# A change to a kernel

A Trainium2 kernel in raw Bass. Each change is traced through the code before it is run; then its result is given, and at the end why.

## The inputs

From the reference program:

~~~python
kernel_name = 'mk_xattn_ffn_d2_seqx_r8_260b86'
~~~

The reference program's inputs, by name, type and shape:

~~~text
x: float32 [4, 256, 256]
ctx_1024: float32 [4, 256, 128]
L0_xattn_in_proj_w: float32 [256, 128]
L0_xattn_conv_w: float32 [256, 4]
L0_xattn_conv_b: float32 [256]
L0_xattn_x_proj_w: float32 [40, 256]
L0_xattn_dt_proj_w: float32 [256, 8]
L0_xattn_dt_proj_b: float32 [256]
L0_xattn_A_log: float32 [256, 16]
L0_xattn_D: float32 [256]
L0_ffn_Wr: float32 [256, 8]
L0_ffn_Wg: float32 [8, 256, 176]
L0_ffn_Wu: float32 [8, 256, 176]
L0_ffn_Wd: float32 [8, 176, 256]
L0_ffn_Sg: float32 [256, 704]
L0_ffn_Su: float32 [256, 704]
L0_ffn_Sd: float32 [704, 256]
L0_ffn_Wsg: float32 [256, 1]
L1_xattn_Wq: float32 [256, 2048]
L1_xattn_Wk: float32 [128, 2048]
L1_xattn_Wv: float32 [128, 2048]
L1_xattn_Wo: float32 [2048, 256]
L1_xattn_gq: float32 [128]
L1_xattn_gk: float32 [128]
L1_ffn_Wg: float32 [16, 256]
L1_ffn_W1: float32 [16, 176, 256]
L1_ffn_W3: float32 [16, 176, 256]
L1_ffn_W2: float32 [16, 256, 176]
L1_ffn_Ws1: float32 [352, 256]
L1_ffn_Ws3: float32 [352, 256]
L1_ffn_Ws2: float32 [256, 352]
~~~

## The kernel

This version passes the check below. Parts that the changes do not touch are left out, as marked.

~~~python
from contextlib import ExitStack
import concourse.bass as bass
from concourse import mybir
P = 128
F32 = mybir.dt.float32
F32R = mybir.dt.float32r
BF16 = mybir.dt.bfloat16
ALU = mybir.AluOpType
ACT = mybir.ActivationFunctionType
AX_X = mybir.AxisListType.X
B, L, DM = 4, 256, 256
T = B * L
NT = T // P
KD = DM // P
HALF = T // 2
TPH = HALF // P
CD = 128
EPS = 1e-5
DI, DS, DC, DR = 256, 16, 4, 8
G = DI // P
LP = L + DC - 1
NBC = 2 * DS
FE = 176
H, HD = 16, 128
HP = 2
NPAIR = H // HP
PC_CONV, PC_CB, PC_DTB, PC_D, PC_A = 0, DC, DC + 1, DC + 2, DC + 3
PC_XP = PC_A + DS
PC_N = PC_XP + DR + NBC
def chunks_of(experts, shared):
    return -(-(experts * FE + shared) // P)
# ... lines 32 to 42 left out
class Shared:
    pass
def product3(pe, out, a, b, first, last):
    pe.matmul(out, a[0], b[0], start=first, stop=False, skip_group_check=True)
    pe.matmul(out, a[0], b[1], start=False, stop=False, skip_group_check=True)
    return pe.matmul(out, a[1], b[0], start=False, stop=last, skip_group_check=True)
def mixer_block(nc, sh, d):
    with ExitStack() as ctx:
        def sb(name, shape, dt=F32):
            return ctx.enter_context(nc.sbuf_tensor("m_" + name, shape, dt))
        def sem(name):
            return ctx.enter_context(nc.semaphore("m_" + name))
        x, ident, bank = sh.x, sh.ident, sh.bank
        w_in = sb("w_in", [P, DI])
        chan = sb("chan", [P, G, PC_N])
        bc_w = sb("bc_w", [P, G, 3 * NBC])
        w_dt = sb("w_dt", [DR, DI])
        sel = sb("sel", [3 * NBC, NBC, P], BF16)
        xpad = sb("xpad", [P, G, B, LP])
        conv = sb("conv", [P, G, T])
        u = sb("u", [P, G, T])
        zs = sb("zs", [P, NT, L])
        zn = sb("zn", [P, NT, L])
        st = sb("st", [P, NT, 6])
        mv = sb("mv", [P, NT, 2])
        vare = sb("vare", [P, NT])
        rstd = sb("rstd", [P, NT])
        bc_hi = sb("bc_hi", [3 * NBC, T], BF16)
        bc_r = sb("bc_r", [3 * NBC, T])
        bc_r2 = sb("bc_r2", [3 * NBC, T])
        bc3 = sb("bc3", [3 * NBC, T], BF16)
        dt_lo = sb("dt_lo", [DR, T])
        an = sb("an", [P, G, DS])
        ae = sb("ae", [P, G, DS])
        dgd = sb("dgd", [P, G, P])
        sp_r = sb("sp_r", [P, G, T])
        sp_e = sb("sp_e", [P, G, T])
        sp_w = sb("sp_w", [P, G, T])
        delta = sb("delta", [P, G, T])
        du = sb("du", [P, G, T])
        b_row = sb("b_row", [P, 2, T])
        da = sb("da", [P, 2, G, B, L])
        dbu = sb("dbu", [P, 2, G, T])
        hst = sb("hst", [P, 2, G, T])
        hc = sb("hc", [P, G, T])
        yz = conv
        ctx_in, w_in_in, chan_in, bc_in, dt_in, x_in, sel_in = (
            sem(n) for n in ("ctx_in", "w_in_in", "chan_in", "bc_in", "dt_in", "x_in", "sel_in"))
        pads, zero_da, xin, xpadded, conv_step, u_ready = (
            sem(n) for n in ("pads", "zero_da", "xin", "xpadded", "conv_step", "u_ready"))
        ln_step, ln_var, ln_rstd, zn_ready, z_ready = (
            sem(n) for n in ("ln_step", "ln_var", "ln_rstd", "zn_ready", "z_ready"))
        bc_psum, dt_psum, bc_step, dt_ready, pre = (
            sem(n) for n in ("bc_psum", "dt_psum", "bc_step", "dt_ready", "pre"))
        sp_act, sp_dve, delta_ready, du_ready, a_exp, a_ready, dg_ready = (
            sem(n) for n in ("sp_act", "sp_dve", "delta_ready", "du_ready", "a_exp", "a_ready", "dg_ready"))
        b_psum, c_psum, b_sb, da_ready, dbu_ready, scanned, hc_ready, y_added, y_final = (
            sem(n) for n in ("b_psum", "c_psum", "b_sb", "da_ready", "dbu_ready", "scanned", "hc_ready",
                             "y_added", "y_final"))
        yz_ready, yT, x_added = (sem(n) for n in ("yz_ready", "yT", "x_added"))
        with nc.Block() as block:
            @block.sync
            def _(sp):
                sp.dma_start(sh.ctxT[:, :], d["ctxT"]).then_inc(ctx_in, 16)
                sp.dma_start(w_in[:, :], d["w_in"]).then_inc(w_in_in, 16)
                sp.dma_start(chan[:, :, :], d["chan"]).then_inc(chan_in, 16)
                for r in range(3):
                    sp.dma_start(bc_w[:, :, r * NBC:(r + 1) * NBC],
                                 d["chan"][:, :, PC_XP + DR:PC_N]).then_inc(bc_in, 16)
                sp.dma_start(x[:, :, :], d["x"].rearrange("(t p) f -> p t f", p=P)).then_inc(x_in, 16)
                sp.dma_start(w_dt[:, :], d["w_dt"]).then_inc(dt_in, 16)
                sp.dma_start(ident[:, :], d["ident"]).then_inc(dt_in, 16)
                sp.dma_start(sel[:, :, :], d["sel"].bitcast(BF16)).then_inc(sel_in, 16)
            @block.tensor
            def _(pe):
                pe.wait_ge(ctx_in, 16)
                pe.wait_ge(w_in_in, 16)
                for g in range(G):
                    for h in range(2):
                        pe.matmul(bank(2 * g + h), w_in[:, g * P:(g + 1) * P],
                                  sh.ctxT[:, h * HALF:(h + 1) * HALF], start=True, stop=True).then_inc(xin, 1)
                pe.wait_ge(u_ready, G)
                pe.wait_ge(bc_in, 48)
                for h in range(2):
                    for g in range(G):
                        mm = pe.matmul(bank(4 + h)[0:3 * NBC, :], bc_w[:, g, :], u[:, g, h * HALF:(h + 1) * HALF],
                                       start=(g == 0), stop=(g == G - 1))
                    mm.then_inc(bc_psum, 1)
                for h in range(2):
                    for g in range(G):
                        mm = pe.matmul(bank(6 + h)[0:DR, :], chan[:, g, PC_XP:PC_XP + DR],
                                       u[:, g, h * HALF:(h + 1) * HALF], start=(g == 0), stop=(g == G - 1))
                    mm.then_inc(dt_psum, 1)
                pe.wait_ge(dt_ready, 2)
                pe.wait_ge(dt_in, 32)
                pe.wait_ge(xpadded, 2 * G)
                for g in range(G):
                    for h in range(2):
                        pe.matmul(bank(2 * g + h), w_dt[:, g * P:(g + 1) * P], dt_lo[:, h * HALF:(h + 1) * HALF],
                                  start=True, stop=True).then_inc(pre, 1)
                pe.wait_ge(dg_ready, 1)
                pe.wait_ge(sp_act, 2 * G)
                for g in range(G):
                    for h in range(2):
                        pe.matmul(bank(2 * g + h), dgd[:, g, :], u[:, g, h * HALF:(h + 1) * HALF],
                                  start=True, stop=False, skip_group_check=True)
                pe.wait_ge(sel_in, 16)
                pe.wait_ge(bc_step, 5)
                def b_rows(n):
                    for h in range(2):
                        mm = pe.matmul(bank(4 + h), sel[:, bass.ds(n, 1), :], bc3[:, h * HALF:(h + 1) * HALF],
                                       start=True, stop=True)
                    mm.then_inc(b_psum, 1)
                def state(n, first=False, last=False):
                    if not first:
                        pe.wait_ge(hc_ready, n * G)
                    for h in range(2):
                        mm = pe.matmul(bank(6 + h), sel[:, bass.ds(n + DS, 1), :], bc3[:, h * HALF:(h + 1) * HALF],
                                       start=True, stop=True)
                    mm.then_inc(c_psum, 1)
                    if not last:
                        pe.wait_ge(b_sb, n + 1)
                        b_rows(n + 1)
                    for g in range(G):
                        pe.wait_ge(hc_ready, n * G + (g + 1))
                        for h in range(2):
                            mm = pe.matmul(bank(2 * g + h), ident[:, :], hc[:, g, h * HALF:(h + 1) * HALF],
                                           start=False, stop=False, skip_group_check=True)
                        mm.then_inc(y_added, 1)
                b_rows(0)
                state(0, first=True)
                with pe.Fori(1, DS - 1) as n:
                    state(n)
                state(DS - 1, last=True)
                for t in range(NT):
                    b, lc = t // 2, t % 2
                    for g in range(G):
                        pe.wait_ge(yz_ready, g + 1)
                        mm = pe.transpose(bank(4 + t // 2)[:, (t % 2) * DM + g * P:(t % 2) * DM + (g + 1) * P],
                                          yz[:, g, b * L + lc * P:b * L + (lc + 1) * P], ident[:, :])
                    mm.then_inc(yT, 1)
            @block.scalar
            def _(act):
                for g in range(G):
                    for h in range(2):
                        act.wait_ge(xin, 2 * g + h + 1)
                        act.activation(xpad[:, g, 2 * h:2 * h + 2, DC - 1:LP],
                                       bank(2 * g + h).rearrange("p (b l) -> p b l", b=2),
                                       ACT.Copy).then_inc(xpadded, 1)
                for g in range(G):
                    act.wait_ge(conv_step, DC * (g + 1))
                    act.activation(u[:, g, :], conv[:, g, :], ACT.Silu, bias=chan[:, g, PC_CB:PC_CB + 1]).then_inc(u_ready, 1)
                act.wait_ge(zn_ready, NT)
                act.activation(zs[:, :, :], zn[:, :, :], ACT.Silu).then_inc(z_ready, 1)
                for h in range(2):
                    act.wait_ge(dt_psum, h + 1)
                    act.activation(dt_lo[:, h * HALF:(h + 1) * HALF], bank(6 + h)[0:DR, :], ACT.Copy).then_inc(dt_ready, 1)
                for g in range(G):
                    act.wait_ge(pre, 2 * g + 2)
                    v = sh.banks(2 * g, 2)
                    bias = chan[:, g, PC_DTB:PC_DTB + 1]
                    act.activation(sp_r[:, g, :], v, ACT.Relu, bias=bias).then_inc(sp_act, 1)
                    act.activation(sp_e[:, g, :], v, ACT.Abs, bias=bias).then_inc(sp_act, 1)
                act.wait_ge(sp_act, 2 * G)
                act.activation(sp_e[:, :, :], sp_e[:, :, :], ACT.Exp, scale=-1.0).then_inc(sp_act, 1)
                act.wait_ge(sp_dve, 1)
                act.activation(delta[:, :, :], sp_w[:, :, :], ACT.Ln).then_inc(sp_act, 1)
                act.activation(ae[:, :, :], chan[:, :, PC_A:PC_A + DS], ACT.Exp).then_inc(a_exp, 1)
                act.wait_ge(a_ready, 1)
                act.wait_ge(delta_ready, 1)
                act.wait_ge(zero_da, 2)
                def state(i, par, first=False):
                    n = i * 2 + par
                    act.wait_ge(b_psum, n + 1)
                    if not first:
                        act.wait_ge(dbu_ready, n * G - G)
                    act.activation(b_row[:, par, :], sh.banks(4, 2), ACT.Copy).then_inc(b_sb, 1)
                    for g in range(G):
                        if not first:
                            act.wait_ge(scanned, n * G - (2 * G - g - 1))
                        act.activation(da[:, par, g, :, 1:L],
                                       delta[:, g, :].rearrange("p (b l) -> p b l", b=B)[:, :, 1:L], ACT.Exp,
                                       scale=an[:, g, bass.ds(n, 1)]).then_inc(da_ready, 1)
                for par in range(2):
                    state(0, par, first=True)
                with act.Fori(1, DS // 2) as i:
                    for par in range(2):
                        state(i, par)
            @block.gpsimd
            def _(pool):
                pool.wait_ge(ln_var, 1)
                pool.tensor_tensor(rstd[:, :], vare[:, :], sh.mhalf[:, 0:NT], ALU.pow).then_inc(ln_rstd, 1)
                pool.wait_ge(du_ready, 1)
                def state(i, par, first=False):
                    n = i * 2 + par
                    pool.wait_ge(b_sb, n + 1)
                    for g in range(G):
                        if not first:
                            pool.wait_ge(scanned, n * G - (2 * G - g - 1))
                        pool.tensor_tensor(dbu[:, par, g, :], du[:, g, :], b_row[:, par, :], ALU.mult).then_inc(dbu_ready, 1)
                for par in range(2):
                    state(0, par, first=True)
                with pool.Fori(1, DS // 2) as i:
                    for par in range(2):
                        state(i, par)
            @block.vector
            def _(dve):
                dve.memset(sh.mhalf[:, :], -0.5).then_inc(pads, 1)
                dve.memset(xpad[:, :, :, 0:DC - 1], 0.0).then_inc(pads, 1)
                for n in range(2):
                    dve.memset(da[:, n, :, :, 0:1], 0.0).then_inc(zero_da, 1)
                dve.wait_ge(x_in, 16)
                for t in range(NT):
                    dve.bn_stats(st[:, t, :], x[:, t, :]).then_inc(ln_step, 1)
                for t in range(NT):
                    dve.wait_ge(ln_step, t + 1)
                    dve.bn_aggr(mv[:, t, :], st[:, t, :]).then_inc(ln_step, 1)
                dve.wait_ge(ln_step, 2 * NT)
                dve.wait_ge(pads, 2)
                dve.tensor_scalar(vare[:, :], mv[:, :, 1], EPS, None, ALU.add).then_inc(ln_var, 1)
                def tap(g, j):
                    src = xpad[:, g, :, j:j + L]
                    out = conv[:, g, :].rearrange("p (b l) -> p b l", b=B)
                    w = chan[:, g, PC_CONV + j:PC_CONV + j + 1]
                    if j == 0:
                        dve.tensor_scalar(out, src, w, None, ALU.mult).then_inc(conv_step, 1)
                    else:
                        dve.wait_ge(conv_step, DC * g + j)
                        dve.scalar_tensor_tensor(out, src, w, out, ALU.mult, ALU.add).then_inc(conv_step, 1)
                dve.wait_ge(chan_in, 16)
                for g in range(G):
                    dve.wait_ge(xpadded, 2 * g + 2)
                    for j in range(DC):
                        tap(g, j)
                dve.wait_ge(ln_rstd, 1)
                for t in range(NT):
                    dve.tensor_scalar(zn[:, t, :], x[:, t, :], mv[:, t, 0:1], rstd[:, t:t + 1],
                                      ALU.subtract, ALU.mult).then_inc(zn_ready, 1)
                dve.wait_ge(dt_in, 32)
                for g in range(G):
                    ins = dve.tensor_scalar(dgd[:, g, :], ident[:, :], chan[:, g, PC_D:PC_D + 1], None, ALU.mult)
                ins.then_inc(dg_ready, 1)
                dve.wait_ge(bc_psum, 2)
                v = sh.banks(4, 2)[0:3 * NBC, :]
                dve.tensor_copy(bc_hi[:, :], v).then_inc(bc_step, 1)
                dve.wait_ge(bc_step, 1)
                dve.tensor_tensor(bc_r[:, :], v, bc_hi[:, :], ALU.subtract).then_inc(bc_step, 1)
                dve.wait_ge(bc_step, 2)
                dve.tensor_copy(bc3[:, :], bc_r[:, :]).then_inc(bc_step, 1)
                dve.wait_ge(bc_step, 3)
                dve.tensor_copy(bc3[0:NBC, :], bc_hi[0:NBC, :]).then_inc(bc_step, 1)
                dve.tensor_tensor(bc3[2 * NBC:3 * NBC, :], bc_r[2 * NBC:3 * NBC, :], bc3[2 * NBC:3 * NBC, :],
                                  ALU.subtract).then_inc(bc_step, 1)
                dve.wait_ge(sp_act, 2 * G + 1)
                dve.tensor_scalar(sp_w[:, :, :], sp_e[:, :, :], 1.0, None, ALU.add).then_inc(sp_dve, 1)
                dve.wait_ge(sp_dve, 1)
                dve.scalar_tensor_tensor(sp_e[:, :, :], sp_w[:, :, :], -1.0, sp_e[:, :, :],
                                         ALU.add, ALU.subtract).then_inc(sp_dve, 1)
                dve.wait_ge(sp_dve, 2)
                dve.tensor_tensor(sp_r[:, :, :], sp_r[:, :, :], sp_e[:, :, :], ALU.subtract).then_inc(sp_dve, 1)
                dve.wait_ge(sp_dve, 3)
                dve.wait_ge(sp_act, 2 * G + 2)
                dve.tensor_tensor(delta[:, :, :], delta[:, :, :], sp_r[:, :, :], ALU.add).then_inc(delta_ready, 1)
                dve.wait_ge(a_exp, 1)
                dve.tensor_scalar(an[:, :, :], ae[:, :, :], -1.0, None, ALU.mult).then_inc(a_ready, 1)
                dve.wait_ge(delta_ready, 1)
                dve.wait_ge(u_ready, G)
                dve.tensor_tensor(du[:, :, :], delta[:, :, :], u[:, :, :], ALU.mult).then_inc(du_ready, 1)
                def states(i, first=False):
                    for par in range(2):
                        n = i * 2 * G
                        for g in range(G):
                            dve.wait_ge(da_ready, n + (par * G + g + 1))
                            dve.wait_ge(dbu_ready, n + (par * G + g + 1))
                            dve.tensor_tensor_scan(hst[:, par, g, :], da[:, par, g, :, :].rearrange("p b l -> p (b l)"),
                                                   dbu[:, par, g, :], 0.0, ALU.mult, ALU.add).then_inc(scanned, 1)
                        dve.wait_ge(c_psum, i * 2 + (par + 1))
                        for g in range(G):
                            dve.wait_ge(scanned, n + (par * G + g + 1))
                            if not (first and par == 0):
                                dve.wait_ge(y_added, n + par * G)
                            dve.tensor_tensor(hc[:, g, :], hst[:, par, g, :], sh.banks(6, 2), ALU.mult).then_inc(hc_ready, 1)
                states(0, first=True)
                with dve.Fori(1, DS // 2) as i:
                    states(i)
                dve.wait_ge(z_ready, 1)
                dve.wait_ge(y_added, G * DS)
                for g in range(G):
                    z = zs[:, :, :].rearrange("p (b g) l -> p b g l", g=G)[:, :, g, :]
                    dve.tensor_tensor(yz[:, g, :].rearrange("p (b l) -> p b l", b=B),
                                      sh.banks(2 * g, 2).rearrange("p (b l) -> p b l", b=B),
                                      z, ALU.mult).then_inc(yz_ready, 1)
                for q in range(NT // 2):
                    dve.wait_ge(yT, 2 * q + 2)
                    xs = x[:, 2 * q:2 * q + 2, :].rearrange("p t f -> p (t f)")
                    dve.tensor_tensor(xs, xs, bank(4 + q), ALU.add).then_inc(x_added, 1)
class NormSems:
    def __init__(self, sem):
        self.step, self.var, self.rstd, self.normed, self.turned, self.hi, self.lo, self.full = (
            sem("n_" + n) for n in ("step", "var", "rstd", "normed", "turned", "hi", "lo", "full"))
def norm_vector(dve, sh, s):
    for h in range(2):
        tiles = range(h * TPH, (h + 1) * TPH)
        for t in tiles:
            dve.bn_stats(sh.st[:, t, :], sh.x[:, t, :]).then_inc(s.step, 1)
        for n, t in enumerate(tiles):
            dve.wait_ge(s.step, 2 * TPH * h + n + 1)
            dve.bn_aggr(sh.mv[:, t, :], sh.st[:, t, :]).then_inc(s.step, 1)
        dve.wait_ge(s.step, 2 * TPH * (h + 1))
        dve.tensor_scalar(sh.vare[:, h * TPH:(h + 1) * TPH], sh.mv[:, h * TPH:(h + 1) * TPH, 1], EPS, None,
                          ALU.add).then_inc(s.var, 1)
    for h in range(2):
        dve.wait_ge(s.rstd, h + 1)
        for t in range(h * TPH, (h + 1) * TPH):
            dve.tensor_scalar(sh.xn[:, t, :], sh.x[:, t, :], sh.mv[:, t, 0:1], sh.rstd[:, t:t + 1],
                              ALU.subtract, ALU.mult).then_inc(s.normed, 1)
def norm_gpsimd(pool, sh, s):
    for h in range(2):
        pool.wait_ge(s.var, h + 1)
        pool.tensor_tensor(sh.rstd[:, h * TPH:(h + 1) * TPH], sh.vare[:, h * TPH:(h + 1) * TPH],
                           sh.mhalf[:, 0:TPH], ALU.pow).then_inc(s.rstd, 1)
def norm_tensor(pe, sh, s):
    for h in range(2):
# ... lines 366 to 371 left out
def turned_view(sh, h):
    return sh.banks(4 + 2 * h, 2).rearrange("p (k t) -> p k t", k=KD)
def norm_scalar(act, sh, s):
    for h in range(2):
        act.wait_ge(s.turned, h + 1)
        act.activation(sh.xT_hi[:, :, h * HALF:(h + 1) * HALF], turned_view(sh, h), ACT.Copy).then_inc(s.hi, 1)
def norm_lo_vector(dve, sh, s, full):
    for h in range(2):
        dve.wait_ge(s.hi, h + 1)
        if full is not None:
            dve.tensor_copy(full[:, :, h * HALF:(h + 1) * HALF], turned_view(sh, h)).then_inc(s.full, 1)
        dve.tensor_tensor(sh.xT_lo[:, :, h * HALF:(h + 1) * HALF], turned_view(sh, h),
                          sh.xT_hi[:, :, h * HALF:(h + 1) * HALF], ALU.subtract).then_inc(s.lo, 1)
GU = 2 * KD * P
WCH = GU + DM
HS = 4
def moe_block(nc, sh, tag, weights, router, scratch, experts, shared, groups, gated, out):
    NC = chunks_of(experts, shared)
    NU = 2 * NC
    ER = experts + (1 if gated else 0)
    E1 = experts + 1
    assert NC % 2 == 1
    with ExitStack() as ctx:
        def sb(name, shape, dt=F32):
            return ctx.enter_context(nc.sbuf_tensor(f"{tag}_{name}", shape, dt))
        def sem(name):
            return ctx.enter_context(nc.semaphore(f"{tag}_{name}"))
        bank, ident, x = sh.bank, sh.ident, sh.x
# ... lines 400 to 436 left out
        def gate_bank(half):
            return bank(4 + 2 * half)
        def up_bank(half):
            return bank(5 + 2 * half)
# ... lines 441 to 447 left out
            def _(sp):
                sp.dma_start(wr[:, :, :], router).then_inc(wr_in, 16)
                for c in range(NC):
                    if c >= 2:
                        sp.wait_ge(dn_lo_s, c - 1)
                    sp.dma_start(raw[:, c % 2, :], weights[c]).then_inc(raw_in[c % 2], 16)
                    if c == 1:
                        sp.wait_ge(cT_ready, 2)
                        sp.dma_start(scratch, cT[:, :]).then_inc(cT_out, 16)
                        sp.wait_ge(cT_out, 16)
                        broadcast(sp, 0)
                    if c >= 1:
                        broadcast(sp, c)
                if out is not None:
                    sp.wait_ge(x_back, NT // 2)
                    for q in range(NT // 2):
                        sp.dma_start(out.rearrange("(t p) f -> p t f", p=P)[:, 2 * q:2 * q + 2, :],
                                     x[:, 2 * q:2 * q + 2, :]).then_inc(stored, 16)
                    sp.wait_ge(stored, 16 * (NT // 2))
# ... lines 467 to 531 left out
                def copies_out():
                    for h in range(2):
                        act.wait_ge(cT_psum, h + 1)
                        act.activation(cT[:, h * HALF:(h + 1) * HALF], bank(1 + h)[0:E1, :], ACT.Copy).then_inc(cT_ready, 1)
# ... lines 536 to 576 left out
            def _(pool):
                norm_gpsimd(pool, sh, s)
                def lo_part(out, whole, hi):
                    return pool.tensor_tensor(out, whole, hi, ALU.subtract)
                pool.wait_ge(gu_hi_s, 1)
                lo_part(gu_lo[:, 0, :], raw[:, 0, 0:GU], gu_hi[:, 0, :]).then_inc(gu_lo_s, 1)
                def chunk(c, par, last=False):
                    if not last:
                        pool.wait_ge(gu_hi_s, c + 2)
                        lo_part(gu_lo[:, (par + 1) % 2, :], raw[:, (par + 1) % 2, 0:GU],
                                gu_hi[:, (par + 1) % 2, :]).then_inc(gu_lo_s, 1)
                    pool.wait_ge(dn_hi_s, c + 1)
                    lo_part(dn_lo[:, par, :], raw[:, par, GU:WCH], dn_hi[:, par, :]).then_inc(dn_lo_s, 1)
                    for half in range(2):
                        pool.wait_ge(h_hi_s, 2 * c + half + 1)
                        hs = 2 * par + half
                        lo_part(h_lo[:, hs, :], hid[:, hs, :], h_hi[:, hs, :]).then_inc(h_lo_s, 1)
                with pool.Fori(0, NC // 2) as i:
                    for par in range(2):
                        chunk(2 * i + par, par)
                chunk(NC - 1, 0, last=True)
# ... lines 598 to 606 left out
                def spread(v, n):
                    return v.unsqueeze(2).to_broadcast([P, NT, n])
# ... lines 609 to 679 left out
QKV = (KD + 2) * HP * HD
WPAIR = QKV + HP * DM
NUA = NPAIR * B
UW = HP * L
def attention_block(nc, sh, d):
    with ExitStack() as ctx:
        def sb(name, shape, dt=F32):
            return ctx.enter_context(nc.sbuf_tensor("a_" + name, shape, dt))
        def sem(name):
            return ctx.enter_context(nc.semaphore("a_" + name))
        bank, ident, x = sh.bank, sh.ident, sh.x
# ... lines 691 to 731 left out
        Q, K, V, QT, KT, OW = (bank(n) for n in (2, 3, 4, 5, 6, 7))
        with nc.Block() as block:
            @block.sync
            def _(sp):
                sp.dma_start(raw[:, 0, :], d["w_pair"][0]).then_inc(raw_in[0], 16)
                sp.dma_start(gq[:, :], d["gq"]).then_inc(g_in, 16)
                sp.dma_start(gk[:, :], d["gk"]).then_inc(g_in, 16)
                sp.dma_start(raw[:, 1, :], d["w_pair"][1]).then_inc(raw_in[1], 16)
                for p in range(2, NPAIR):
                    sp.wait_ge(w_lo_s, p - 1)
                    sp.wait_ge(out_ps, B * (p - 1))
                    sp.dma_start(raw[:, p % 2, :], d["w_pair"][p]).then_inc(raw_in[p % 2], 16)
# ... lines 744 to 899 left out
            def _(pool):
                norm_gpsimd(pool, sh, s)
                pool.wait_ge(w_hi_s, 1)
                pool.tensor_tensor(w_lo[:, 0, :], raw[:, 0, 0:QKV], w_hi[:, 0, :], ALU.subtract).then_inc(w_lo_s, 1)
                pool.wait_ge(c_hi_s, 1)
                pool.tensor_tensor(c_lo[:, :], sh.ctxT[:, :], c_hi[:, :], ALU.subtract).then_inc(c_lo_s, 1)
                def rms(t, n):
                    pool.wait_ge(ms, t + 1)
                    if not (isinstance(t, int) and t < 2):
                        pool.wait_ge(qkn_s, t - 1)
                    pool.tensor_tensor(rr[:, n % 2, :], ss[:, n % 2, :], eps[:, :], ALU.add).then_inc(mse_s, 1)
                    pool.wait_ge(mse_s, t + 1)
                    pool.tensor_tensor(rr[:, n % 2, :], rr[:, n % 2, :], sh.mhalf[:, 0:8], ALU.pow).then_inc(rr_s, 1)
                pool.memset(eps[:, :], EPS).then_inc(eps_s, 1)
                pool.wait_ge(eps_s, 1)
                rms(0, 0)
                rms(1, 1)
                def step(i, n):
                    t = i * ATT_BODY + n
                    static = isinstance(i, int)
                    if static and t > NUA - 3:
                        return
                    rms(t + 2, n + 2)
                    if n % B == 1 and not (static and t > NUA - B):
                        slot = (n // B + 1) % 2
                        pool.wait_ge(w_hi_s, i * 2 + (n // B + 2))
                        pool.tensor_tensor(w_lo[:, slot, :], raw[:, slot, 0:QKV], w_hi[:, slot, :], ALU.subtract)\
                            .then_inc(w_lo_s, 1)
                steps(pool, step)
            @block.vector
            def _(dve):
# ... lines 931 to 947 left out
                def maxima(t, n):
                    for hh in range(HP):
                        dve.wait_ge(sc_ps, HP * t + hh + 1)
                        dve.tensor_reduce(nmax[:, n % 2, 2 * hh:2 * hh + 2], bank(hh).rearrange("p (a k) -> p a k", k=L),
                                          AX_X, ALU.max, negate=True).then_inc(max_s, 1)
                def normalised(t, n, hh):
                    dve.wait_ge(exp_s, HP * t + hh + 1)
                    dve.reciprocal(rinv[:, n % 2, 2 * hh:2 * hh + 2], rsum[:, n % 2, 2 * hh:2 * hh + 2]).then_inc(rinv_s, 1)
                    dve.wait_ge(rinv_s, HP * t + hh + 1)
                    for m in range(2 * hh, 2 * hh + 2):
                        ins = dve.tensor_scalar(pn[:, n % 2, m, :], pe_[:, n % 2, m, :], rinv[:, n % 2, m:m + 1], None, ALU.mult)
                    ins.then_inc(pn_s, 1)
                def first_probabilities(t, n):
                    dve.wait_ge(pT_ps, HP * t + 1)
# ... lines 962 to 969 left out
                def residual(t, n):
                    b = n % B
                    dve.wait_ge(out_ps, t + 1)
                    xs = x[:, 2 * b:2 * b + 2, :].rearrange("p t f -> p (t f)")
                    dve.tensor_tensor(xs, xs, OW, ALU.add).then_inc(out_s, 1)
                for t in range(2):
                    mean_squares(t, t)
# ... lines 977 to 997 left out
ATT_BODY = 2 * B
ATT_PEEL = 4
ATT_LOOPS = 3
def build(nc, d, out, stages=4):
    with ExitStack() as ctx:
        sh = Shared()
        def sb(name, shape, dt=F32):
            return ctx.enter_context(nc.sbuf_tensor(name, shape, dt))
        psum = ctx.enter_context(nc.psum_tensor("psum", [P, 8, 512], F32))
        sh.bank = lambda n: psum[:, n, :]
        sh.banks = lambda n, k: psum[:, n:n + k, :].rearrange("p b n -> p (b n)")
        sh.x = sb("x", [P, NT, DM])
        sh.xn = sb("xn", [P, NT, DM])
        sh.ident = sb("ident", [P, P])
        sh.ctxT = sb("ctxT", [P, T])
        sh.mhalf = sb("mhalf", [P, 8])
        sh.st = sb("st", [P, NT, 6])
        sh.mv = sb("mv", [P, NT, 2])
        sh.vare = sb("vare", [P, NT])
        sh.rstd = sb("rstd", [P, NT])
        mixer_block(nc, sh, d)
        sh.xT_hi = sb("xT_hi", [P, KD, T], F32R)
        sh.xT_lo = sb("xT_lo", [P, KD, T], F32R)
# ... lines 1021 to 1026 left out
        if stages in (1, 3):
            stored = ctx.enter_context(nc.semaphore("stored"))
            with nc.Block() as block:
                @block.sync
                def _(sp):
                    sp.dma_start(out.rearrange("(t p) f -> p t f", p=P), sh.x[:, :, :]).then_inc(stored, 16)
                    sp.wait_ge(stored, 16)
def layout(a):
# ... lines 1035 to 1037 left out
    def channels(v):
        return v.reshape(G, P, -1).transpose(1, 0, 2)
# ... lines 1040 to 1044 left out
    def wide(w, shared):
        return np.concatenate([w.transpose(1, 0, 2).reshape(DM, -1), shared], axis=1)
# ... lines 1047 to 1050 left out
    out = {
        "ctxT": c(a["ctx_1024"].reshape(T, CD).T),
        "x": c(a["x"].reshape(T, DM)),
        "w_in": c(a[m + "in_proj_w"].T),
        "w_dt": c(a[m + "dt_proj_w"].T),
        "chan": c(channels(np.concatenate([
            a[m + "conv_w"], a[m + "conv_b"][:, None], a[m + "dt_proj_b"][:, None], a[m + "D"][:, None],
            a[m + "A_log"], a[m + "x_proj_w"].T], axis=1))),
# ... lines 1059 to 1073 left out
    sel = np.zeros((3, NBC, NBC, P), np.uint16)
# ... lines 1075 to 1078 left out
def program(nc, arrays, stages=4):
    d = {name: nc.dram_tensor(f"in_{name}", v.shape, mybir.dt.from_np(v.dtype), kind="ExternalInput").ap()
         for name, v in arrays.items()}
    d["scratch0"] = nc.dram_tensor("scratch0", (9, T), F32).ap()
    d["scratch1"] = nc.dram_tensor("scratch1", (17, T), F32).ap()
    out = nc.dram_tensor("out", (T, DM), F32, kind="ExternalOutput").ap()
# ... lines 1085 to 1094 left out
~~~

## The check

Each version is built for the chip and then run in the instruction-level simulator with its race detector on. The run must end, and the outputs must be finite and agree with the reference within bounds. A version can fail by a data race, a semaphore race, a deadlock, NaN or inf, wrong values, a read of memory that it has not written, or a refusal by the build. The simulator fills memory that was never written with NaN and refuses most reads of bytes that still belong to an earlier tile. The race detector takes semaphore waits and drains, with what follows from them, as order. Queue order serves between TensorE's matmuls and transposes, except in the row-tile case below; on another engine it does not order a compute instruction's write after an earlier compute instruction's read, whatever the distance. It also counts as data races, when nothing orders them, two engines on one PSUM bank and 32-partition quadrant, reads included; two matmuls from different row tiles of one tiling mode into one bank and quadrant; and two Pool instructions in which different Q7 cores both read or both write the same 16 partitions, the cores being counted from each operand's start partition. A wait on an engine's compute instruction covers its earlier compute instructions. Most reads of SBUF or PSUM bytes last written under another tensor's name are refused, padding included.

## Change 1, to the kernel above

~~~diff
--- before.py
+++ after.py
@@ -56,22 +56,22 @@
         w_in = sb("w_in", [P, DI])
         chan = sb("chan", [P, G, PC_N])
         bc_w = sb("bc_w", [P, G, 3 * NBC])
-        w_dt = sb("w_dt", [DR, DI])
+        w_dt = sb("w_dt", [DR + 1, DI])
         sel = sb("sel", [3 * NBC, NBC, P], BF16)
         xpad = sb("xpad", [P, G, B, LP])
         conv = sb("conv", [P, G, T])
         u = sb("u", [P, G, T])
         zs = sb("zs", [P, NT, L])
-        zn = sb("zn", [P, NT, L])
         st = sb("st", [P, NT, 6])
         mv = sb("mv", [P, NT, 2])
         vare = sb("vare", [P, NT])
         rstd = sb("rstd", [P, NT])
+        nmr = sb("nmr", [P, NT])
         bc_hi = sb("bc_hi", [3 * NBC, T], BF16)
         bc_r = sb("bc_r", [3 * NBC, T])
         bc_r2 = sb("bc_r2", [3 * NBC, T])
         bc3 = sb("bc3", [3 * NBC, T], BF16)
-        dt_lo = sb("dt_lo", [DR, T])
+        dt_lo = sb("dt_lo", [DR + 1, T])
         an = sb("an", [P, G, DS])
         ae = sb("ae", [P, G, DS])
         dgd = sb("dgd", [P, G, P])
@@ -84,21 +84,23 @@
         da = sb("da", [P, 2, G, B, L])
         dbu = sb("dbu", [P, 2, G, T])
         hst = sb("hst", [P, 2, G, T])
-        hc = sb("hc", [P, G, T])
+        hc = (sb("hc", [P, G, T]), sp_r)
+        c_row = sp_e
         yz = conv
         ctx_in, w_in_in, chan_in, bc_in, dt_in, x_in, sel_in = (
             sem(n) for n in ("ctx_in", "w_in_in", "chan_in", "bc_in", "dt_in", "x_in", "sel_in"))
         pads, zero_da, xin, xpadded, conv_step, u_ready = (
             sem(n) for n in ("pads", "zero_da", "xin", "xpadded", "conv_step", "u_ready"))
-        ln_step, ln_var, ln_rstd, zn_ready, z_ready = (
-            sem(n) for n in ("ln_step", "ln_var", "ln_rstd", "zn_ready", "z_ready"))
+        ln_step, ln_var, ln_rstd, ln_shift, z_ready = (
+            sem(n) for n in ("ln_step", "ln_var", "ln_rstd", "ln_shift", "z_ready"))
         bc_psum, dt_psum, bc_step, dt_ready, pre = (
             sem(n) for n in ("bc_psum", "dt_psum", "bc_step", "dt_ready", "pre"))
-        sp_act, sp_dve, delta_ready, du_ready, a_exp, a_ready, dg_ready = (
-            sem(n) for n in ("sp_act", "sp_dve", "delta_ready", "du_ready", "a_exp", "a_ready", "dg_ready"))
-        b_psum, c_psum, b_sb, da_ready, dbu_ready, scanned, hc_ready, y_added, y_final = (
-            sem(n) for n in ("b_psum", "c_psum", "b_sb", "da_ready", "dbu_ready", "scanned", "hc_ready",
-                             "y_added", "y_final"))
+        sp_abs, sp_exp, sp_w_s, sp_t, sp_r_s, sp_ln = (
+            sem(n) for n in ("sp_abs", "sp_exp", "sp_w_done", "sp_t_done", "sp_r_done", "sp_ln"))
+        delta_ready, du_ready, a_exp, a_ready, dg_ready = (
+            sem(n) for n in ("delta_ready", "du_ready", "a_exp", "a_ready", "dg_ready"))
+        b_psum, c_psum, b_sb, c_sb, da_ready, dbu_ready, scanned, hc_ready, y_added = (
+            sem(n) for n in ("b_psum", "c_psum", "b_sb", "c_sb", "da_ready", "dbu_ready", "scanned", "hc_ready", "y_added"))
         yz_ready, yT, x_added = (sem(n) for n in ("yz_ready", "yT", "x_added"))
         with nc.Block() as block:
             @block.sync
@@ -121,66 +123,69 @@
                     for h in range(2):
                         pe.matmul(bank(2 * g + h), w_in[:, g * P:(g + 1) * P],
                                   sh.ctxT[:, h * HALF:(h + 1) * HALF], start=True, stop=True).then_inc(xin, 1)
-                pe.wait_ge(u_ready, G)
                 pe.wait_ge(bc_in, 48)
-                for h in range(2):
-                    for g in range(G):
+                for g in range(G):
+                    pe.wait_ge(u_ready, g + 1)
+                    for h in range(2):
+                        mm = pe.matmul(bank(6 + h)[0:DR, :], chan[:, g, PC_XP:PC_XP + DR],
+                                       u[:, g, h * HALF:(h + 1) * HALF], start=(g == 0), stop=(g == G - 1),
+                                       skip_group_check=True)
+                        if g == G - 1:
+                            mm.then_inc(dt_psum, 1)
+                    for h in range(2):
                         mm = pe.matmul(bank(4 + h)[0:3 * NBC, :], bc_w[:, g, :], u[:, g, h * HALF:(h + 1) * HALF],
-                                       start=(g == 0), stop=(g == G - 1))
-                    mm.then_inc(bc_psum, 1)
-                for h in range(2):
-                    for g in range(G):
-                        mm = pe.matmul(bank(6 + h)[0:DR, :], chan[:, g, PC_XP:PC_XP + DR],
-                                       u[:, g, h * HALF:(h + 1) * HALF], start=(g == 0), stop=(g == G - 1))
-                    mm.then_inc(dt_psum, 1)
-                pe.wait_ge(dt_ready, 2)
+                                       start=(g == 0), stop=(g == G - 1), skip_group_check=True)
+                        if g == G - 1:
+                            mm.then_inc(bc_psum, 1)
                 pe.wait_ge(dt_in, 32)
                 pe.wait_ge(xpadded, 2 * G)
                 for g in range(G):
                     for h in range(2):
-                        pe.matmul(bank(2 * g + h), w_dt[:, g * P:(g + 1) * P], dt_lo[:, h * HALF:(h + 1) * HALF],
-                                  start=True, stop=True).then_inc(pre, 1)
+                        pe.wait_ge(dt_ready, h + 1)
+                        mm = pe.matmul(bank(2 * g + h), w_dt[:, g * P:(g + 1) * P], dt_lo[:, h * HALF:(h + 1) * HALF],
+                                       start=True, stop=True)
+                    mm.then_inc(pre, 1)
+                def rows(n):
+                    for psum, sem_, at in ((4, b_psum, 0), (6, c_psum, DS)):
+                        if not (isinstance(n, int) and n == 0):
+                            pe.wait_ge((c_sb if at else b_sb), n)
+                        for h in range(2):
+                            mm = pe.matmul(bank(psum + h), sel[:, bass.ds(n + at, 1), :], bc3[:, h * HALF:(h + 1) * HALF],
+                                           start=True, stop=True)
+                        mm.then_inc(sem_, 1)
+                pe.wait_ge(sel_in, 16)
+                pe.wait_ge(bc_step, 5)
+                rows(0)
                 pe.wait_ge(dg_ready, 1)
-                pe.wait_ge(sp_act, 2 * G)
-                for g in range(G):
+                for g in range(G):
+                    pe.wait_ge(sp_abs, g + 1)
+                    pe.wait_ge(sp_r_s, g + 1)
                     for h in range(2):
                         pe.matmul(bank(2 * g + h), dgd[:, g, :], u[:, g, h * HALF:(h + 1) * HALF],
                                   start=True, stop=False, skip_group_check=True)
-                pe.wait_ge(sel_in, 16)
-                pe.wait_ge(bc_step, 5)
-                def b_rows(n):
-                    for h in range(2):
-                        mm = pe.matmul(bank(4 + h), sel[:, bass.ds(n, 1), :], bc3[:, h * HALF:(h + 1) * HALF],
-                                       start=True, stop=True)
-                    mm.then_inc(b_psum, 1)
-                def state(n, first=False, last=False):
-                    if not first:
-                        pe.wait_ge(hc_ready, n * G)
-                    for h in range(2):
-                        mm = pe.matmul(bank(6 + h), sel[:, bass.ds(n + DS, 1), :], bc3[:, h * HALF:(h + 1) * HALF],
-                                       start=True, stop=True)
-                    mm.then_inc(c_psum, 1)
+                def state(i, par, last=False):
+                    n = i * 2 + par
                     if not last:
-                        pe.wait_ge(b_sb, n + 1)
-                        b_rows(n + 1)
+                        rows(n + 1)
                     for g in range(G):
                         pe.wait_ge(hc_ready, n * G + (g + 1))
                         for h in range(2):
-                            mm = pe.matmul(bank(2 * g + h), ident[:, :], hc[:, g, h * HALF:(h + 1) * HALF],
+                            mm = pe.matmul(bank(2 * g + h), ident[:, :], hc[par][:, g, h * HALF:(h + 1) * HALF],
                                            start=False, stop=False, skip_group_check=True)
                         mm.then_inc(y_added, 1)
-                b_rows(0)
-                state(0, first=True)
-                with pe.Fori(1, DS - 1) as n:
-                    state(n)
-                state(DS - 1, last=True)
-                for t in range(NT):
-                    b, lc = t // 2, t % 2
-                    for g in range(G):
-                        pe.wait_ge(yz_ready, g + 1)
+                with pe.Fori(0, DS // 2 - 1) as i:
+                    for par in range(2):
+                        state(i, par)
+                state(DS // 2 - 1, 0)
+                state(DS // 2 - 1, 1, last=True)
+                for g in range(G):
+                    pe.wait_ge(yz_ready, g + 1)
+                    for t in range(NT):
+                        b, lc = t // 2, t % 2
                         mm = pe.transpose(bank(4 + t // 2)[:, (t % 2) * DM + g * P:(t % 2) * DM + (g + 1) * P],
                                           yz[:, g, b * L + lc * P:b * L + (lc + 1) * P], ident[:, :])
-                    mm.then_inc(yT, 1)
+                        if g == G - 1:
+                            mm.then_inc(yT, 1)
             @block.scalar
             def _(act):
                 for g in range(G):
@@ -192,52 +197,63 @@
                 for g in range(G):
                     act.wait_ge(conv_step, DC * (g + 1))
                     act.activation(u[:, g, :], conv[:, g, :], ACT.Silu, bias=chan[:, g, PC_CB:PC_CB + 1]).then_inc(u_ready, 1)
-                act.wait_ge(zn_ready, NT)
-                act.activation(zs[:, :, :], zn[:, :, :], ACT.Silu).then_inc(z_ready, 1)
+                act.wait_ge(pads, 3)
                 for h in range(2):
                     act.wait_ge(dt_psum, h + 1)
-                    act.activation(dt_lo[:, h * HALF:(h + 1) * HALF], bank(6 + h)[0:DR, :], ACT.Copy).then_inc(dt_ready, 1)
-                for g in range(G):
-                    act.wait_ge(pre, 2 * g + 2)
-                    v = sh.banks(2 * g, 2)
-                    bias = chan[:, g, PC_DTB:PC_DTB + 1]
-                    act.activation(sp_r[:, g, :], v, ACT.Relu, bias=bias).then_inc(sp_act, 1)
-                    act.activation(sp_e[:, g, :], v, ACT.Abs, bias=bias).then_inc(sp_act, 1)
-                act.wait_ge(sp_act, 2 * G)
-                act.activation(sp_e[:, :, :], sp_e[:, :, :], ACT.Exp, scale=-1.0).then_inc(sp_act, 1)
-                act.wait_ge(sp_dve, 1)
-                act.activation(delta[:, :, :], sp_w[:, :, :], ACT.Ln).then_inc(sp_act, 1)
+                    act.activation(dt_lo[0:DR, h * HALF:(h + 1) * HALF], bank(6 + h)[0:DR, :], ACT.Copy).then_inc(dt_ready, 1)
+                for g in range(G):
+                    act.wait_ge(pre, g + 1)
+                    act.activation(sp_e[:, g, :], sh.banks(2 * g, 2), ACT.Abs).then_inc(sp_abs, 1)
+                for g in range(G):
+                    act.wait_ge(sp_abs, g + 1)
+                    act.activation(sp_e[:, g, :], sp_e[:, g, :], ACT.Exp, scale=-1.0).then_inc(sp_exp, 1)
                 act.activation(ae[:, :, :], chan[:, :, PC_A:PC_A + DS], ACT.Exp).then_inc(a_exp, 1)
+                act.wait_ge(b_psum, 1)
+                act.activation(b_row[:, 0, :], sh.banks(4, 2), ACT.Copy).then_inc(b_sb, 1)
+                for g in range(G):
+                    act.wait_ge(sp_w_s, g + 1)
+                    act.activation(delta[:, g, :], sp_w[:, g, :], ACT.Ln).then_inc(sp_ln, 1)
                 act.wait_ge(a_ready, 1)
-                act.wait_ge(delta_ready, 1)
                 act.wait_ge(zero_da, 2)
                 def state(i, par, first=False):
                     n = i * 2 + par
-                    act.wait_ge(b_psum, n + 1)
-                    if not first:
-                        act.wait_ge(dbu_ready, n * G - G)
-                    act.activation(b_row[:, par, :], sh.banks(4, 2), ACT.Copy).then_inc(b_sb, 1)
+                    if not (first and par == 0):
+                        act.wait_ge(b_psum, n + 1)
+                        if not first:
+                            act.wait_ge(dbu_ready, n * G - G)
+                        act.activation(b_row[:, par, :], sh.banks(4, 2), ACT.Copy).then_inc(b_sb, 1)
                     for g in range(G):
-                        if not first:
+                        if first:
+                            act.wait_ge(delta_ready, g + 1)
+                        else:
                             act.wait_ge(scanned, n * G - (2 * G - g - 1))
                         act.activation(da[:, par, g, :, 1:L],
                                        delta[:, g, :].rearrange("p (b l) -> p b l", b=B)[:, :, 1:L], ACT.Exp,
                                        scale=an[:, g, bass.ds(n, 1)]).then_inc(da_ready, 1)
+                    act.wait_ge(c_psum, n + 1)
+                    if not first:
+                        act.wait_ge(hc_ready, n * G - G)
+                    act.activation(c_row[:, par, :], sh.banks(6, 2), ACT.Copy).then_inc(c_sb, 1)
                 for par in range(2):
                     state(0, par, first=True)
                 with act.Fori(1, DS // 2) as i:
                     for par in range(2):
                         state(i, par)
+                act.wait_ge(ln_shift, 1)
+                for t in range(NT):
+                    ins = act.activation(zs[:, t, :], x[:, t, :], ACT.Silu, bias=nmr[:, t:t + 1], scale=rstd[:, t:t + 1])
+                ins.then_inc(z_ready, 1)
             @block.gpsimd
             def _(pool):
                 pool.wait_ge(ln_var, 1)
                 pool.tensor_tensor(rstd[:, :], vare[:, :], sh.mhalf[:, 0:NT], ALU.pow).then_inc(ln_rstd, 1)
-                pool.wait_ge(du_ready, 1)
                 def state(i, par, first=False):
                     n = i * 2 + par
                     pool.wait_ge(b_sb, n + 1)
                     for g in range(G):
-                        if not first:
+                        if first:
+                            pool.wait_ge(du_ready, g + 1)
+                        else:
                             pool.wait_ge(scanned, n * G - (2 * G - g - 1))
                         pool.tensor_tensor(dbu[:, par, g, :], du[:, g, :], b_row[:, par, :], ALU.mult).then_inc(dbu_ready, 1)
                 for par in range(2):
@@ -251,15 +267,7 @@
                 dve.memset(xpad[:, :, :, 0:DC - 1], 0.0).then_inc(pads, 1)
                 for n in range(2):
                     dve.memset(da[:, n, :, :, 0:1], 0.0).then_inc(zero_da, 1)
-                dve.wait_ge(x_in, 16)
-                for t in range(NT):
-                    dve.bn_stats(st[:, t, :], x[:, t, :]).then_inc(ln_step, 1)
-                for t in range(NT):
-                    dve.wait_ge(ln_step, t + 1)
-                    dve.bn_aggr(mv[:, t, :], st[:, t, :]).then_inc(ln_step, 1)
-                dve.wait_ge(ln_step, 2 * NT)
-                dve.wait_ge(pads, 2)
-                dve.tensor_scalar(vare[:, :], mv[:, :, 1], EPS, None, ALU.add).then_inc(ln_var, 1)
+                dve.memset(dt_lo[:, :], 1.0).then_inc(pads, 1)
                 def tap(g, j):
                     src = xpad[:, g, :, j:j + L]
                     out = conv[:, g, :].rearrange("p (b l) -> p b l", b=B)
@@ -269,15 +277,20 @@
                     else:
                         dve.wait_ge(conv_step, DC * g + j)
                         dve.scalar_tensor_tensor(out, src, w, out, ALU.mult, ALU.add).then_inc(conv_step, 1)
+                dve.wait_ge(pads, 3)
                 dve.wait_ge(chan_in, 16)
                 for g in range(G):
                     dve.wait_ge(xpadded, 2 * g + 2)
                     for j in range(DC):
                         tap(g, j)
-                dve.wait_ge(ln_rstd, 1)
+                dve.wait_ge(x_in, 16)
                 for t in range(NT):
-                    dve.tensor_scalar(zn[:, t, :], x[:, t, :], mv[:, t, 0:1], rstd[:, t:t + 1],
-                                      ALU.subtract, ALU.mult).then_inc(zn_ready, 1)
+                    dve.bn_stats(st[:, t, :], x[:, t, :]).then_inc(ln_step, 1)
+                for t in range(NT):
+                    dve.wait_ge(ln_step, t + 1)
+                    dve.bn_aggr(mv[:, t, :], st[:, t, :]).then_inc(ln_step, 1)
+                dve.wait_ge(ln_step, 2 * NT)
+                dve.tensor_scalar(vare[:, :], mv[:, :, 1], EPS, None, ALU.add).then_inc(ln_var, 1)
                 dve.wait_ge(dt_in, 32)
                 for g in range(G):
                     ins = dve.tensor_scalar(dgd[:, g, :], ident[:, :], chan[:, g, PC_D:PC_D + 1], None, ALU.mult)
@@ -293,21 +306,27 @@
                 dve.tensor_copy(bc3[0:NBC, :], bc_hi[0:NBC, :]).then_inc(bc_step, 1)
                 dve.tensor_tensor(bc3[2 * NBC:3 * NBC, :], bc_r[2 * NBC:3 * NBC, :], bc3[2 * NBC:3 * NBC, :],
                                   ALU.subtract).then_inc(bc_step, 1)
-                dve.wait_ge(sp_act, 2 * G + 1)
-                dve.tensor_scalar(sp_w[:, :, :], sp_e[:, :, :], 1.0, None, ALU.add).then_inc(sp_dve, 1)
-                dve.wait_ge(sp_dve, 1)
-                dve.scalar_tensor_tensor(sp_e[:, :, :], sp_w[:, :, :], -1.0, sp_e[:, :, :],
-                                         ALU.add, ALU.subtract).then_inc(sp_dve, 1)
-                dve.wait_ge(sp_dve, 2)
-                dve.tensor_tensor(sp_r[:, :, :], sp_r[:, :, :], sp_e[:, :, :], ALU.subtract).then_inc(sp_dve, 1)
-                dve.wait_ge(sp_dve, 3)
-                dve.wait_ge(sp_act, 2 * G + 2)
-                dve.tensor_tensor(delta[:, :, :], delta[:, :, :], sp_r[:, :, :], ALU.add).then_inc(delta_ready, 1)
+                for g in range(G):
+                    dve.wait_ge(sp_exp, g + 1)
+                    dve.tensor_scalar(sp_w[:, g, :], sp_e[:, g, :], 1.0, None, ALU.add).then_inc(sp_w_s, 1)
+                for g in range(G):
+                    dve.wait_ge(sp_w_s, g + 1)
+                    dve.scalar_tensor_tensor(sp_e[:, g, :], sp_w[:, g, :], -1.0, sp_e[:, g, :],
+                                             ALU.add, ALU.subtract).then_inc(sp_t, 1)
+                    dve.wait_ge(sp_t, g + 1)
+                    dve.scalar_tensor_tensor(sp_r[:, g, :], sh.banks(2 * g, 2), 0.0, sp_e[:, g, :],
+                                             ALU.max, ALU.subtract).then_inc(sp_r_s, 1)
                 dve.wait_ge(a_exp, 1)
                 dve.tensor_scalar(an[:, :, :], ae[:, :, :], -1.0, None, ALU.mult).then_inc(a_ready, 1)
-                dve.wait_ge(delta_ready, 1)
-                dve.wait_ge(u_ready, G)
-                dve.tensor_tensor(du[:, :, :], delta[:, :, :], u[:, :, :], ALU.mult).then_inc(du_ready, 1)
+                for g in range(G):
+                    dve.wait_ge(sp_r_s, g + 1)
+                    dve.wait_ge(sp_ln, g + 1)
+                    dve.tensor_tensor(delta[:, g, :], delta[:, g, :], sp_r[:, g, :], ALU.add).then_inc(delta_ready, 1)
+                    dve.wait_ge(delta_ready, g + 1)
+                    dve.wait_ge(u_ready, G)
+                    dve.tensor_tensor(du[:, g, :], delta[:, g, :], u[:, g, :], ALU.mult).then_inc(du_ready, 1)
+                dve.wait_ge(ln_rstd, 1)
+                dve.scalar_tensor_tensor(nmr[:, :], mv[:, :, 0], -1.0, rstd[:, :], ALU.mult, ALU.mult).then_inc(ln_shift, 1)
                 def states(i, first=False):
                     for par in range(2):
                         n = i * 2 * G
@@ -316,18 +335,19 @@
                             dve.wait_ge(dbu_ready, n + (par * G + g + 1))
                             dve.tensor_tensor_scan(hst[:, par, g, :], da[:, par, g, :, :].rearrange("p b l -> p (b l)"),
                                                    dbu[:, par, g, :], 0.0, ALU.mult, ALU.add).then_inc(scanned, 1)
-                        dve.wait_ge(c_psum, i * 2 + (par + 1))
+                        dve.wait_ge(c_sb, i * 2 + (par + 1))
                         for g in range(G):
                             dve.wait_ge(scanned, n + (par * G + g + 1))
-                            if not (first and par == 0):
-                                dve.wait_ge(y_added, n + par * G)
-                            dve.tensor_tensor(hc[:, g, :], hst[:, par, g, :], sh.banks(6, 2), ALU.mult).then_inc(hc_ready, 1)
+                            if not first:
+                                dve.wait_ge(y_added, n + (par * G - 2 * G + g + 1))
+                            dve.tensor_tensor(hc[par][:, g, :], hst[:, par, g, :], c_row[:, par, :], ALU.mult)\
+                                .then_inc(hc_ready, 1)
                 states(0, first=True)
                 with dve.Fori(1, DS // 2) as i:
                     states(i)
                 dve.wait_ge(z_ready, 1)
-                dve.wait_ge(y_added, G * DS)
-                for g in range(G):
+                for g in range(G):
+                    dve.wait_ge(y_added, G * DS - G + g + 1)
                     z = zs[:, :, :].rearrange("p (b g) l -> p b g l", g=G)[:, :, g, :]
                     dve.tensor_tensor(yz[:, g, :].rearrange("p (b l) -> p b l", b=B),
                                       sh.banks(2 * g, 2).rearrange("p (b l) -> p b l", b=B),
@@ -1052,7 +1072,7 @@
         "ctxT": c(a["ctx_1024"].reshape(T, CD).T),
         "x": c(a["x"].reshape(T, DM)),
         "w_in": c(a[m + "in_proj_w"].T),
-        "w_dt": c(a[m + "dt_proj_w"].T),
+        "w_dt": c(np.concatenate([a[m + "dt_proj_w"].T, a[m + "dt_proj_b"][None, :]], axis=0)),
         "chan": c(channels(np.concatenate([
             a[m + "conv_w"], a[m + "conv_b"][:, None], a[m + "dt_proj_b"][:, None], a[m + "D"][:, None],
             a[m + "A_log"], a[m + "x_proj_w"].T], axis=1))),
~~~

### Trace

1. The hunks in order.
 - Buffers: `w_dt` and `dt_lo` grow from 8 to 9 partitions. `zn` goes and `nmr` [128,8] comes. `hc` becomes the pair (own tensor, `sp_r`), and `c_row = sp_e`.
 - Semaphores: `zn_ready`, `sp_act`, `sp_dve` and `y_final` go. `ln_shift`, the six `sp_*` and `c_sb` come.
 - Tensor: the dt and bc products interleave by g. `pre` counts once per g. `rows(n)` fills banks 4-5 and 6-7 a state ahead. The D product waits on `sp_abs` and `sp_r_s`. `hc[par]` alternates. Transposes run g outermost.
 - Scalar: `dt_lo[0:DR]` after `pads` 3; Abs, Exp and Ln per g; `b_row[:,0]` early; `c_row` copied from banks 6-7; `zs` straight from `x` after the loop.
 - Pool: `du_ready` per g.
 - Vector: memset of `dt_lo`, layer statistics moved after the taps, softplus per g, `nmr`, `hc` from `c_row`, final `y_added` wait per g.
 - Host: `w_dt` gains the bias row.

2. The ones row. `dve.memset(dt_lo[:, :], 1.0)` writes partitions 0-8 and is the third and last `pads` increment. Scalar waits `pads` 3, then overwrites rows 0-7, and Tensor waits `dt_ready`, so row 8 holds 1.0 under its own name. The host concatenates [8,256] with [1,256], and `sp.dma_start(w_dt[:, :], d["w_dt"])` matches at [9,256]. The product is therefore dt plus bias, replacing the dropped `bias=`. `pool.tensor_tensor` on `mhalf` follows `ln_var`, which Vector issues after `dve.wait_ge(pads, 3)`; the xpad margin is covered by the same wait.

3. The early products. For g=0, dt goes to banks 6 and 7 and bc to 4 and 5, all with start; g=1 accumulates. Does one open group clear another's written bits? Each bank carries one group, and the Trainium skill's PSUM page limits the clear to the output's own bank. `dt_psum` reaches 1 after bank 6 is complete, so Scalar reads bank 6 while Tensor writes 7, 4 and 5. Vector reads 4-5 only at `bc_psum` 2. `chan` is loaded by then, since `u_ready` follows `conv_step`, which follows `chan_in`.

4. Softplus. `pre` 1 means banks 0-1 are done; their old contents were read by `xpadded` 4. Abs(g) reads banks 2g,2g+1, Exp waits `sp_abs` g+1, `sp_w` waits `sp_exp` g+1, the in-place `sp_e` waits `sp_w_s` g+1, and `sp_r` waits `sp_t` g+1. The last reads one PSUM tensor and one SBUF tensor, which is legal on Vector. Its value is max(v,0) - ((w-1)-e), the same as before. The D product into those banks waits both `sp_abs` and `sp_r_s`, so neither reader meets it. Ln waits `sp_w_s`, and the delta add waits `sp_r_s` and `sp_ln`. No pair here stays open.

5. Is `rows(0)` safe ahead of D? Banks 4-5 were last read by Vector's bc operations, covered by `bc_step` 5. Banks 6-7 were read by the two dt copies, covered by `dt_ready` 2 in the pre loop. `bc3` is complete at 5. Banks 0-3 are untouched, so the answer is yes.

6. Aliases. Scalar's first `c_row[:, 0, :]` write lands on `sp_e[:,0]`; the preceding da loop waits `delta_ready` 1 and 2, and each delta add waited for `sp_r_s`, so Vector's reads of `sp_e` are complete. `hc[1]` overwrites `sp_r` from Vector itself, where queue order does not serve a write after a read. The scan waits `da_ready`, whose producer waited `delta_ready` 2, so the delta adds that read `sp_r` are finished. The names remain `sp_e` and `sp_r`, so no stale-name read arises.

7. Steady state, by number.
 - n=0: Tensor's `state(0,0)` calls `rows(1)`, waiting `b_sb` 1 then `c_sb` 1. Scalar gives `b_sb` 1 early and `c_sb` 1 after da.
 - n=2: Scalar waits `b_psum` 3 and `dbu_ready` 2 (Pool finished with `b_row[0]`), `scanned` 1 and 2, `c_psum` 3, and `hc_ready` 2 (both readers of `c_row[0]`). Vector waits `y_added` 4+(0-4+0+1)=1, then 2: Tensor finished reading `hc[0]`.
 - n=3: `y_added` 3 and 4, the readers of `hc[1]`.
 - n=15: `rows(15)` is issued by `state(7,0)` with `b_sb` 15 and `c_sb` 15; the last state issues none. Tensor's loop covers i=0..6 and two printed calls cover i=7, giving 16 states.

8. Could these waits form a cycle? Tensor at n needs `c_sb` n+1, then `hc_ready` 2n+2. Scalar at n+1 needs `b_psum` n+2, issued before Tensor waits for hc of n, and `hc_ready` of n-1. Vector at n needs `c_sb` n+1 and `y_added` of n-2. Every wait points to an earlier state or an earlier stage. At the head, Scalar's `b_psum` 1 needs `bc_step` 5, which Vector issues before its `sp_exp` wait; `a_exp` precedes that wait on Scalar. Pool's `ln_var` comes before bc on Vector, so `ln_rstd` cannot block. The cycle is absent.

9. The z path. `nmr` = (mean × -1) × rstd, after `ln_rstd`; `mv` was settled at `ln_step` 16. Scalar waits `ln_shift` 1, which carries `x_in`, rstd and nmr, then computes silu(x·rstd - mean·rstd). Scale and bias are [128,1], a form the ScalarE page allows. `z_ready` sits on the last tile and covers the earlier ones. Vector waits it before altering `x`, so the residual write cannot overtake Scalar's reads.

10. The tail. `y_added` 31 means the last state's g=0 is in; Vector reads banks 0-1 while Tensor adds into 2-3. Transposes into 4-7 follow `yz_ready`, which Vector gives after `z_ready`, later on Scalar than every `b_row` and `c_row` copy. In the g=1 pass `yT` reaches 2q+2 after both tiles of bank 4+q; no later transpose touches that bank. Columns (t%2)·256+g·128 are disjoint and nothing accumulates. `yz` reuses `conv`, whose Scalar reads closed with `u_ready`.

11. Resources: zn frees 8 KiB a partition and nmr costs 32 bytes. Semaphores net four more. Each is incremented by one engine or awaited at its full DMA total.

12. Weighing: no fault was found. The riskiest new access is Vector's write of `hc[1]` over `sp_r`, closed by `dve.wait_ge(da_ready, n + (par * G + g + 1))` through Scalar's `act.wait_ge(delta_ready, g + 1)`. A residual doubt is the negative constant in the register-based `y_added` wait, which evaluates to 1 or more on every trip. The forecast is a pass.

Verdict before the run: it passes the check (chance of passing: 88 in 100).

### Result

The version passed the check.

## Why change 1 passed

A near version failed with a data race:

~~~text
RaceCondition: Single-core race (core 0)
READ(m_xpad) without proper synchronization with prior op WRITE(m_xpad) which is DVE instruction #2, but this READ is only synchronized with DVE instructions through #0.
Prior Instruction I-395 : DVE Memset out=[dt.float32@m_xpad_set:[[2072, 128], [259, 8], [1, 3]]] mode=Const constant=0  update:S[m_pads]++1
[cut]
~~~

From that version to this one:

~~~diff
--- before.py
+++ after.py
@@ -278,4 +278,5 @@
                         dve.wait_ge(conv_step, DC * g + j)
                         dve.scalar_tensor_tensor(out, src, w, out, ALU.mult, ALU.add).then_inc(conv_step, 1)
+                dve.wait_ge(pads, 3)
                 dve.wait_ge(chan_in, 16)
                 for g in range(G):
~~~

The change moves the layer statistics behind the taps and drops `dve.wait_ge(pads, 2)` that stood before them. In the old kernel that line, and the `ln_step` waits on Vector instructions issued after the memset, ordered `dve.memset(xpad[:, :, :, 0:DC - 1], 0.0)` before the tap reads of `xpad[:, g, :, j:j + L]`.

`dve.wait_ge(xpadded, 2 * g + 2)` cannot replace it: Scalar fills columns `DC - 1:LP` after waiting only `xin`, so it carries no news of the memset. Scalar's `act.wait_ge(pads, 3)` is issued after its `u_ready` activations, too late for the taps.

The new `dve.wait_ge(pads, 3)` before the taps restores the order. Vector's three `pads` increments are `mhalf`, `xpad` and `dt_lo`, so 3 means all are finished.

The near version lacks only that line. Its message names the Memset of `m_xpad` that updates `m_pads`, and a read synchronized only through instruction #0; the reader is likely the first tap. The rule is from the check and the message: queue order on Vector does not order a read after a write, a wait does. The Trainium skill's VectorE page likewise says the drain does not make such a read safe. The near version on a chip: not run.

The trace in hindsight. The forecast was right. Step 2 decided it: "the xpad margin is covered by the same wait" names the line whose absence fails in the near version, though in half a sentence and without noting that the old `dve.wait_ge(pads, 2)` had left. 

Recounted: `y_added` waits 1 and 2 at n=2, 3 and 4 at n=3, 31 for the last state's g=0; 14 + 2 Tensor states; net four semaphores.

Step 12 ranked `hc[1]` over `sp_r` as riskiest; the run settles that and the negative constant in the `y_added` wait, in the simulator. One place was not traced: the scan rewriting `hst[par]`, which is ordered through `rows(n)` after Tensor's `hc_ready` waits of state n-2. No step rested on left-out lines.

To carry over. When a change moves a block that contains a wait, list every later access on that engine that the wait ordered, including reads of memory the same engine set earlier, and find the line that now orders each.
